# A change to a kernel

A Trainium2 kernel in raw Bass. Each change is traced through the code before it is run; then its result is given, and at the end why.

## The inputs

The reference program's inputs, by name, type and shape:

~~~text
L0_attn_x: float32 [1, 1024, 512]
L0_attn_wq_a: float32 [128, 512]
L0_attn_q_a_ln_w: float32 [128]
L0_attn_wq_b: float32 [4096, 128]
L0_attn_wkv_a: float32 [96, 512]
L0_attn_kv_a_ln_w: float32 [32]
L0_attn_wkv_b: float32 [6144, 32]
L0_attn_wo: float32 [512, 4096]
L0_ffn_gate_w: int32 [1376, 512]
L0_ffn_gate_s: float32 [1]
L0_ffn_up_w: int32 [1376, 512]
L0_ffn_up_s: float32 [1]
L0_ffn_down_w: int32 [512, 1376]
L0_ffn_down_s: float32 [1]
L0_c: float32 [1, 512]
L0_wmod: float32 [512, 3072]
~~~

## The kernel

This version passes the check below. Parts that the changes do not touch are left out, as marked.

~~~python
import concourse.bass as bass
from concourse import mybir
from concourse.alu_op_type import AluOpType as ALU
from contextlib import ExitStack, contextmanager
import math
import numpy as np
F32 = mybir.dt.float32
F32R = mybir.dt.float32r
BF16 = mybir.dt.bfloat16
I32 = mybir.dt.int32
ACT = mybir.ActivationFunctionType
AX = mybir.AxisListType
P = 128
S, D, H = 1024, 512, 32
R, L, HALF = 128, 32, 32
NOPE, VD = 64, 128
I = 1376
G, HG = 8, 4
KR = 2 * HALF + L
KD = D // P
NS = S // P
QB = 512
NQB = S // QB
NC, IT = I // P, I % P
EPS_RMS, EPS_LN = 1e-6, 1e-5
FLOOR = 0.25
MASKED = -1e30
STEPS = [(qb, kt) for qb in range(NQB) for kt in range((qb + 1) * QB // P)]
NSTEP = len(STEPS)
def softmax_scale():
    m = 0.1 * math.log(128.0) + 1.0
    return (NOPE + 2 * HALF) ** -0.5 * m * m
def width(qb, kt):
    return min(QB, (qb + 1) * QB - kt * P)
class Count:
    def __init__(self, handle):
        self.h, self.n = handle, 0
    def inc(self, ins, k=1):
        ins.then_inc(self.h, k)
        self.n += k
        return self.n
def build(nc, t, out):
    pe, act, dve, pool, sp = nc.tensor, nc.scalar, nc.vector, nc.gpsimd, nc.sync
    top = ExitStack()
    with top:
        def sem(name):
            return Count(top.enter_context(nc.semaphore(name)))
        def sb(name, shape, dt=F32, where=top):
            return where.enter_context(nc.sbuf_tensor(name, shape, dt))
        s_seen = [sem("s_seen_pool"), sem("s_seen_sp")]
        def wait(eng, s, value):
            eng.wait_ge(s.h, value)
            if not isinstance(value, int) and eng in (sp, pool):
                eng.sem_inc(s_seen[eng is sp].h, 1)
        PS = top.enter_context(nc.psum_tensor("PS", [P, 8, 512], F32))
        ident = sb("ident", [P, P])
        ones = sb("ones", [P, P])
        gate_a = sb("gate_a", [P, D])
        gate_b = sb("gate_b", [P, D])
        lnq = sb("lnq", [P, 1])
# ... lines 61 to 71 left out
        def barrier():
            nc.all_engine_barrier()
# ... lines 74 to 78 left out
        s_const.inc(pool.affine_select(out=ident[:], in_=ident[:], compare_op=ALU.not_equal, fill=1.0,
                                       base=0, pattern=[[-1, P]], channel_multiplier=1))
        with ExitStack() as shared:
            KH = sb("KH", [P, S], F32R, shared)
            KL = sb("KL", [P, S], F32R, shared)
            V = sb("V", [P, NS, L], F32, shared)
            QNH = sb("QNH", [P, S], F32R, shared)
            QNL = sb("QNL", [P, S], F32R, shared)
            cos = sb("cos", [P, S], F32, shared)
            sin = sb("sin", [P, S], F32, shared)
# ... lines 89 to 104 left out
    PS, ident, mv, stats, rstd, mod_col, eps = (sh[k] for k in ("PS", "ident", "mv", "stats", "rstd", "mod_col", "eps"))
# ... lines 106 to 125 left out
        hf, d = divmod(n, KD)
# ... lines 127 to 130 left out
        cols = slice(hf * 512, hf * 512 + 512)
# ... lines 132 to 142 left out
def phase_inputs(nc, t, c, sb, sem, wait, sh):
    pe, act, dve, pool, sp = nc.tensor, nc.scalar, nc.vector, nc.gpsimd, nc.sync
    g = lambda k: sh[k]
    PS, ident, ones, KH, KL, V, QNH, QNL, cos, sin = map(g, ("PS", "ident", "ones", "KH", "KL", "V", "QNH", "QNL", "cos", "sin"))
    gate_a, gate_b, lnq, lnkv, ffn_s, mod_col, eps = map(g, (
        "gate_a", "gate_b", "lnq", "lnkv", "ffn_s", "mod_col", "eps"))
# ... lines 149 to 152 left out
    WA = sb("WA", [P, KD, R + KR + 2 * HALF], F32, c)
    WAH = sb("WAH", [P, KD, R + KR + 2 * HALF], F32R, c)
    WAL = sb("WAL", [P, KD, R + KR + 2 * HALF], F32R, c)
# ... lines 156 to 159 left out
    KF = sb("KF", [P, S], F32, c)
# ... lines 161 to 185 left out
        last = dve.tensor_scalar(scb[:, k, :], ones[:], cT[:, 1, k:k + 1], None, ALU.mult)
# ... lines 187 to 189 left out
    ORDER = [1, 0, 4, 3, 2, 5]
    wait(pe, s_const, 5)
    wait(pe, s_scb, 1)
    for n, which in enumerate(ORDER):
# ... lines 194 to 198 left out
        if n < 4:
# ... lines 200 to 208 left out
            wait(pe, s_mc, n + 1)
        else:
            for k in range(KD):
                ins = pe.matmul(PS[:, n, :], scb[:, k, :], wm[:, b, k, :], start=(k == 0), stop=(k == KD - 1))
# ... lines 213 to 215 left out
            wait(dve, s_mc, s_mc.n)
            dst = gate_a if n == 4 else gate_b
            s_mc.inc(dve.tensor_scalar(tmp[:, 1, :], tmp[:, 0, :], -1.0, None, ALU.mult))
            wait(dve, s_mc, s_mc.n)
            s_mc.inc(dve.tensor_tensor(tmp[:, 1, :], tmp[:, 0, :], tmp[:, 1, :], ALU.max))
            wait(dve, s_mc, s_mc.n)
            s_mc.inc(dve.tensor_scalar(tmp[:, 1, :], tmp[:, 1, :], FLOOR, None, ALU.max))
            s_mc.inc(dve.tensor_scalar(tmp[:, 0, :], tmp[:, 0, :], 0.0, 2.0, ALU.is_ge, ALU.mult))
            wait(dve, s_mc, s_mc.n)
            s_mc.inc(dve.scalar_tensor_tensor(out=dst[:], in0=tmp[:, 0, :], scalar=-1.0, in1=tmp[:, 1, :],
                                              op0=ALU.add, op1=ALU.mult))
            wait(pe, s_mc, s_mc.n)
            wait(dve, s_mc, s_mc.n)
    s_wah = sem("s_wah")
    wait(act, s_wa, 16)
    s_wah.inc(act.activation(WAH[:], WA[:], ACT.Copy))
    wait(pool, s_wah, 1)
    s_wal = sem("s_wal")
    s_wal.inc(pool.tensor_tensor(WAL[:], WA[:], WAH[:].bitcast(F32), ALU.subtract))
    s_hi, s_lo, s_tr, s_full = normalise_transpose(
        nc, c, sb, sem, wait, "1", x, lambda e, st: wait(e, s_xt[st], 16), lambda e: wait(e, s_mc, 4), hH, hL,
        dict(sh, which=0))
    s_pj, s_sq, s_ss, s_rt, s_inv, s_kv = (sem(n) for n in ("s_pj", "s_sqr", "s_ss", "s_rt", "s_inv", "s_kv"))
# ... lines 239 to 241 left out
    for hf in range(2):
        cols = slice(hf * 512, hf * 512 + 512)
        wait(pe, s_lo, KD * (hf + 1))
        for bank, lo, m in ((hf, 0, R), (2 + hf, R, KR), (4 + hf, R + KR, 2 * HALF)):
            for n, (w, h) in enumerate(((WAH, hH), (WAL, hH), (WAH, hL))):
                for k in range(KD):
                    ins = pe.matmul(PS[0:m, bank, :], w[:, k, lo:lo + m], h[:, k, cols],
                                    start=(n == 0 and k == 0), stop=(n == 2 and k == KD - 1))
            s_pj.inc(ins)
    lat = slice(2 * HALF, KR)
    rot = slice(0, 2 * HALF)
    wait(dve, s_rope, 48)
    for hf in range(2):
        cols = slice(hf * 512, hf * 512 + 512)
        wait(act, s_pj, 3 * hf + 1)
        if hf:
# ... lines 258 to 262 left out
        if hf:
            wait(pe, s_rt, 2)
        s_ss.inc(pe.matmul(PS[:, 6, :], ones[:], tmp[:, 0, :], start=True, stop=True))
        wait(pe, s_sq, 2 * hf + 2)
        s_ss.inc(pe.matmul(PS[lat, 7, :], ones[lat, 0:L], tmp[lat, 1, :], start=True, stop=True))
        wait(act, s_ss, 2 * hf + 1)
        s_rt.inc(act.activation(tmp[:, 0, :], PS[:, 6, :], ACT.Sqrt, scale=1.0 / R, bias=eps[:, 0:1]))
# ... lines 270 to 276 left out
        if hf:
            wait(dve, s_kv, 2)
        s_ev.inc(dve.tensor_tensor(tmp[:, 2, :], PS[:, hf, :], tmp[:, 0, :], ALU.mult))
        wait(dve, s_ev, s_ev.n)
        s_ev.inc(dve.tensor_copy(QNH[:, cols], tmp[:, 2, :]))
        wait(dve, s_ev, s_ev.n)
        s_ev.inc(dve.tensor_tensor(QNL[:, cols], tmp[:, 2, :], QNH[:, cols].bitcast(F32), ALU.subtract))
        s_ev.inc(dve.scalar_tensor_tensor(out=KF[lat, cols], in0=PS[lat, 2 + hf, :], scalar=lnkv[lat, :],
                                          in1=tmp[lat, 1, :], op0=ALU.mult, op1=ALU.mult))
        wait(dve, s_ev, s_ev.n)
        s_ev.inc(dve.tensor_tensor(tmp[rot, 2, :], PS[rot, 2 + hf, :], cos[rot, cols], ALU.mult))
        wait(dve, s_pj, 3 * hf + 3)
        s_ev.inc(dve.tensor_tensor(tmp[rot, 0, :], PS[rot, 4 + hf, :], swap_sin[:, cols], ALU.mult))
        wait(dve, s_ev, s_ev.n)
        s_kv.inc(dve.tensor_tensor(KF[rot, cols], tmp[rot, 2, :], tmp[rot, 0, :], ALU.add))
        wait(dve, s_kv, s_kv.n)
        s_kv.inc(dve.tensor_copy(KH[0:KR, cols], KF[0:KR, cols]))
        wait(dve, s_kv, s_kv.n)
        s_kv.inc(dve.tensor_tensor(KL[0:KR, cols], KF[0:KR, cols], KH[0:KR, cols].bitcast(F32), ALU.subtract))
    s_k1 = sem("s_k1")
    s_k1.inc(dve.memset(KH[KR:KR + 1, :].bitcast(F32), 1.0))
    wait(pe, s_kv, 6)
    wait(pe, s_inv, 4)
    wait(pe, s_rt, 4)
    for kt in range(NS):
        ins = pe.transpose(PS[:, 6, kt * L:(kt + 1) * L], KF[lat, kt * P:(kt + 1) * P], ident[lat, lat])
    s_v = sem("s_v")
    s_v.inc(ins)
    wait(dve, s_v, 1)
    s_k1.inc(dve.tensor_copy(V[:].rearrange("p n l -> p (n l)"), PS[:, 6, 0:NS * L]))
    wait(dve, s_k1, 2)
def phase_attention(nc, t, c, sb, sem, wait, sh):
    pe, act, dve, pool, sp = nc.tensor, nc.scalar, nc.vector, nc.gpsimd, nc.sync
    g = lambda k: sh[k]
    PS, ident, ones, KH, KL, V, QNH, QNL, cos, sin = map(g, ("PS", "ident", "ones", "KH", "KL", "V", "QNH", "QNL", "cos", "sin"))
    lnq, attn = g("lnq"), g("attn")
    Q = sb("Q", [P, 2, 2, HG, S], F32R, c)
    WP = sb("WP", [P, 2 * P], F32, c)
    WN = sb("WN", [NOPE, HG, R], F32, c)
    WK = sb("WK", [NOPE, HG, L], F32, c)
    WF = sb("WF", [P, 3 * P], F32, c)
    WH = sb("WH", [P, 3 * P], F32R, c)
    WL = sb("WL", [P, 3 * P], F32R, c)
    RT = sb("RT", [P, 4, 512], F32, c)
    RE = sb("RE", [P, 2, 512], F32, c)
    TQ = sb("TQ", [P, 2, 3, 2, 512], F32R, c)
    PR = sb("PR", [P, 3, HG, QB], F32, c)
    NMa = sb("NMa", [P, HG, NS], F32, c)
    NMb = sb("NMb", [P, HG, NS // 2], F32, c)
    NM = sb("NM", [HG * NS, P], F32R, c)
    RD = sb("RD", [P, QB], F32, c)
    identb = sb("identb", [P, P], BF16, c)
    maskb = sb("maskb", [P, P], BF16, c)
    s_w = sem("s_w")
    s_wf = sem("s_wf")
    s_wh = sem("s_wh")
    s_wl = sem("s_wl")
    s_af = sem("s_af")
    s_ar = sem("s_ar")
    s_re = sem("s_re")
    s_th = sem("s_th")
    s_tl = sem("s_tl")
    s_q = [sem("s_q0"), sem("s_q1")]
    s_nm = sem("s_nm")
    s_nd = sem("s_nd")
    s_st = sem("s_st")
    s_p = sem("s_p")
    s_pv = sem("s_pv")
    s_o = sem("s_o")
    s_rd = sem("s_rd")
    s_mk = sem("s_mk")
    UNITS = 1 + 6 + 12 * HG + 1
    NPAIR = 2 * NSTEP
    s_mk.inc(pool.memset(identb[:], 0.0))
    s_mk.inc(pool.memset(maskb[:], 0.0))
    wait(pool, s_mk, 2)
    s_mk.inc(pool.affine_select(out=identb[:], in_=identb[:], compare_op=ALU.not_equal, fill=1.0, base=0,
                                pattern=[[-1, P]], channel_multiplier=1))
    s_mk.inc(pool.affine_select(out=maskb[:], in_=maskb[:], compare_op=ALU.is_ge, fill=MASKED, base=0,
                                pattern=[[-1, P]], channel_multiplier=1))
    wait(pe, s_mk, 4)
    dve.sem_inc(s_ar.h, 2)
    dve.sem_inc(s_o.h, 1)
    act.sem_inc(s_p.h, 2)
    pe.sem_inc(s_pv.h, 3)
    def load_weights(grp):
        s_w.inc(sp.dma_start(WP[:], t["wq_pe"][bass.ds(grp, 1)].rearrange("g p n -> (g p) n")), 16)
        s_w.inc(sp.dma_start(WN[:].rearrange("p h r -> p (h r)"),
                             t["wq_nope"][bass.ds(grp, 1)].rearrange("g p n -> (g p) n")), 16)
        s_w.inc(sp.dma_start(WK[:].rearrange("p h r -> p (h r)"),
                             t["wk"][bass.ds(grp, 1)].rearrange("g p n -> (g p) n")), 16)
    def side_units(grp, par):
        first = UNITS * grp
        work = []
        def bank(u):
            return PS[:, 6 + u % 2, :]
        def begin(u):
            wait(pe, s_ar, first + u + 1)
        def weights_pe():
            begin(0)
            wait(pe, s_w, 48 * (grp + 1))
            for h in range(HG):
                ins = pe.matmul(bank(0)[:, h * L:(h + 1) * L], WN[:, h, :], WK[:, h, :], start=True, stop=True)
            s_af.inc(ins)
            wait(dve, s_w, 48 * (grp + 1))
            wait(dve, s_wh, grp)
            wait(dve, s_wl, grp)
            s_wf.inc(dve.tensor_scalar(WF[:, 0:2 * P], WP[:], lnq[:], None, ALU.mult))
            wait(dve, s_af, first + 1)
            ins = dve.tensor_scalar(WF[:, 2 * P:], bank(0)[:, 0:HG * L], lnq[:], None, ALU.mult)
            s_ar.inc(ins)
        def weights_split():
            wait(act, s_wf, grp + 1)
            wait(act, s_ar, 2 + first + 1)
            wait(act, s_af, first)
            s_wh.inc(act.activation(WH[:], WF[:], ACT.Copy))
            wait(pool, s_wh, grp + 1)
            s_wl.inc(pool.tensor_tensor(WL[:], WF[:], WH[:].bitcast(F32), ALU.subtract))
        def project(u, block, hf):
            cols = slice(hf * 512, hf * 512 + 512)
            begin(u)
            wait(pe, s_wl, grp + 1)
            for n, (w, q) in enumerate(((WH, QNH), (WL, QNH), (WH, QNL))):
                ins = pe.matmul(bank(u), w[:, block * P:(block + 1) * P], q[:, cols], start=(n == 0), stop=(n == 2))
            s_af.inc(ins)
        def rotary(hf):
            cols = slice(hf * 512, hf * 512 + 512)
            u = 1 + 3 * hf
            half = 2 * grp + hf
            project(u, 0, hf)
            project(u + 1, 1, hf)
            wait(dve, s_af, first + u + 1)
            wait(dve, s_re, 2 * half)
            dve.tensor_tensor(RT[:, 0, :], bank(u), cos[:, cols], ALU.mult)
            s_ar.inc(dve.tensor_tensor(RT[:, 3, :], bank(u), sin[:, cols], ALU.mult))
            wait(dve, s_af, first + u + 2)
            dve.tensor_tensor(RT[:, 1, :], bank(u + 1), sin[:, cols], ALU.mult)
            ins = dve.tensor_tensor(RT[:, 2, :], bank(u + 1), cos[:, cols], ALU.mult)
            s_ar.inc(ins)
            wait(pool, s_ar, 2 + first + u + 2)
            wait(pool, s_tl, half)
            s_re.inc(pool.tensor_tensor(RE[:, 0, :], RT[:, 0, :], RT[:, 1, :], ALU.subtract))
            s_re.inc(pool.tensor_tensor(RE[:, 1, :], RT[:, 2, :], RT[:, 3, :], ALU.add))
        def split(hf):
            u = 3 + 3 * hf
            half = 2 * grp + hf
            project(u, 2, hf)
            wait(act, s_q[hf], 192 * grp)
            wait(act, s_re, 2 * half + 2)
            s_th.inc(act.activation(TQ[:, hf, 0:2, 0, :], RE[:], ACT.Copy))
            wait(act, s_af, first + u + 1)
            s_th.inc(act.activation(TQ[:, hf, 2, 0, :], bank(u), ACT.Copy))
            wait(dve, s_th, 2 * half + 2)
            s_ar.inc(dve.tensor_tensor(TQ[:, hf, 2, 1, :], bank(u), TQ[:, hf, 2, 0, :].bitcast(F32), ALU.subtract))
            wait(pool, s_th, 2 * half + 1)
            s_tl.inc(pool.tensor_tensor(TQ[:, hf, 0:2, 1, :], RE[:], TQ[:, hf, 0:2, 0, :].bitcast(F32), ALU.subtract))
            wait(sp, s_ar, first + u + 1 + 2)
            wait(sp, s_tl, half + 1)
            for h in range(HG):
                for b in range(3):
                    s_q[hf].inc(sp.dma_start(
                        Q[b * 32:(b + 1) * 32, par, :, h, hf * 512:(hf + 1) * 512].bitcast(F32),
                        TQ[h * 32:(h + 1) * 32, hf, b, :, :].bitcast(F32)), 16)
        order = [(h, qt, 0) for qt in range(NS // 2) for h in range(HG)]
        order += [(h, qt, part) for qt in range(NS // 2, NS) for h in range(HG) for part in range(2)]
        def max_unit(u, h, qt, part):
            begin(u)
            wait(pe, s_q[qt * P // 512], 192 * (grp + 1))
            lo = part * 512
            n = min(512, (qt + 1) * P - lo)
            diagonal = (qt + 1) * P == lo + n
            ins = pe.matmul(bank(u)[:, 0:n], Q[0:KR, par, 0, h, qt * P:(qt + 1) * P], KH[0:KR, lo:lo + n],
                            start=True, stop=not diagonal)
            if diagonal:
                ins = pe.matmul(bank(u)[:, n - P:n], identb[:], maskb[:], start=False, stop=True)
            s_af.inc(ins)
            wait(dve, s_af, first + u + 1)
            dst = NMb[:, h, qt - NS // 2:qt - NS // 2 + 1] if part else NMa[:, h, qt:qt + 1]
            s_ar.inc(dve.tensor_reduce(dst, bank(u)[:, 0:n], axis=AX.X, op=ALU.max, negate=True))
        def rows():
            wait(dve, s_ar, 2 + first + UNITS - 1)
            s_nm.inc(dve.tensor_tensor(NMa[:, :, NS // 2:], NMa[:, :, NS // 2:], NMb[:], ALU.min))
            begin(UNITS - 1)
            wait(pe, s_nm, grp + 1)
            s_af.inc(pe.transpose(bank(UNITS - 1)[0:HG * NS, 0:P], NMa[:].rearrange("p h n -> p (h n)"), ident[:]))
            wait(dve, s_af, first + UNITS)
            wait(dve, s_nd, 16 * grp)
            ins = dve.tensor_copy(NM[:], bank(UNITS - 1)[0:HG * NS, 0:P])
            s_ar.inc(ins)
            wait(sp, s_ar, 2 + first + UNITS)
            s_nd.inc(sp.dma_start(Q[KR:KR + 1, par, 0, :, :].rearrange("p h (n q) -> p (h n) q", q=P).bitcast(F32),
                                  NM[:].bitcast(F32)), 16)
        work = [(0, weights_pe), (1, weights_split), (2, lambda: rotary(0)), (3, lambda: split(0)),
                (3, lambda: rotary(1)), (4, lambda: split(1))]
        for n, (h, qt, part) in enumerate(order):
            step = 4 if n < 3 else 5 + (n - 3) * 5 // (len(order) - 3)
            work.append((step, lambda u=7 + n, h=h, qt=qt, part=part: max_unit(u, h, qt, part)))
        work.append((10, rows))
        return work
    def scores(grp, par, s):
        qb, kt = STEPS[s]
        w = width(qb, kt)
        q0 = (qb + 1) * QB - w
        diagonal = kt * P >= qb * QB
        for p in range(2):
            pair = NPAIR * grp + 2 * s + p
            wait(pe, s_p, pair + 1)
            if s == 0 and p == 0:
                wait(pe, s_nd, 16 * (grp + 1))
            for h in (2 * p, 2 * p + 1):
                dst = PS[:, h, 0:w]
                ks = slice(kt * P, (kt + 1) * P)
                pe.matmul(dst, KH[0:KR + 1, ks], Q[0:KR + 1, par, 0, h, q0:q0 + w], start=True, stop=False)
                pe.matmul(dst, KL[0:KR, ks], Q[0:KR, par, 0, h, q0:q0 + w], start=False, stop=False)
                ins = pe.matmul(dst, KH[0:KR, ks], Q[0:KR, par, 1, h, q0:q0 + w], start=False, stop=not diagonal)
                if diagonal:
                    ins = pe.matmul(PS[:, h, 0:P], maskb[:], identb[:], start=False, stop=True)
            s_st.inc(ins)
            wait(act, s_st, pair + 1)
            wait(act, s_pv, NSTEP * grp + s + 1)
            s_p.inc(act.activation(PR[:, s % 3, 2 * p:2 * p + 2, 0:w], PS[:, 2 * p:2 * p + 2, 0:w], ACT.Exp))
    def values(grp, s):
        qb, kt = STEPS[s]
        w = width(qb, kt)
        wait(pe, s_p, 2 + NPAIR * grp + 2 * s + 2)
        if kt == 0:
            wait(pe, s_o, 1 + 2 * grp + qb)
        last = kt == (qb + 1) * QB // P - 1
        for bank, of in ((4, V[:, kt, :]), (5, ones[:, 0:L])):
            for h in range(HG):
                ins = pe.matmul(PS[h * L:(h + 1) * L, bank, QB - w:QB], of, PR[:, s % 3, h, 0:w],
                                start=(kt == 0), stop=last)
        s_pv.inc(ins)
    def store(grp, qb):
        wait(dve, s_pv, 3 + NSTEP * grp + (4 if qb == 0 else NSTEP))
        s_rd.inc(dve.reciprocal(RD[:], PS[:, 5, :]))
        wait(dve, s_rd, 2 * grp + qb + 1)
        s_o.inc(dve.tensor_tensor(attn[:, bass.ds(grp, 1), qb * QB:(qb + 1) * QB].rearrange("p g q -> p (g q)"),
                                  PS[:, 4, :], RD[:], ALU.mult))
    def window(grp, par, side):
        if side:
            wait(sp, s_wf, grp + 1)
            wait(sp, s_af, UNITS * grp + 1)
            load_weights(grp + 1)
        work = side_units(grp + 1, 1 - par) if side else []
        for s in range(NSTEP):
            scores(grp, par, s)
            if s > 0:
                values(grp, s - 1)
            if s == 4:
                store(grp, 0)
            for step, f in work:
                if step == s:
                    f()
        values(grp, NSTEP - 1)
        store(grp, 1)
    load_weights(0)
    for step, f in side_units(0, 0):
        f()
    with nc.Fori(0, (G - 2) // 2) as i:
        window(2 * i, 0, True)
        window(2 * i + 1, 1, True)
    window(G - 2, 0, True)
    window(G - 1, 1, False)
    for e in (act, pe):
        wait(e, s_o, 1 + 2 * G)
    wait(sp, s_nd, 16 * G)
def phase_project(nc, t, c, sb, sem, wait, sh):
    pe, act, dve, pool, sp = nc.tensor, nc.scalar, nc.vector, nc.gpsimd, nc.sync
    g = lambda k: sh[k]
    PS, attn, gate_a, x1, h2H, h2L = map(g, ("PS", "attn", "gate_a", "x1", "h2H", "h2L"))
    s_xr = sem("s_xr")
    s_xr.inc(act.dma_start(x1[:], t["x"].rearrange("(n p) d -> p n d", p=P)), 16)
    s_x1 = sem("s_x1")
    with ExitStack() as m:
        MH = sb("MH", [P, G, D], F32R, m)
        ML = sb("ML", [P, G, D], F32R, m)
        WO = sb("WO", [P, 2, HG, D], F32, m)
        WV = sb("WV", [P, 2, HG, L], F32, m)
        AH = sb("AH", [P, 2, G, P], F32R, m)
        AL = sb("AL", [P, 2, G, P], F32R, m)
        Y = sb("Y", [P, 2, D], F32, m)
        s_wo = [sem("s_wo0"), sem("s_wo1")]
        s_mm, s_mh, s_ml = sem("s_mm"), sem("s_mh"), sem("s_ml")
        for grp in range(G):
            b = grp % 2
            if grp >= 2:
                wait(sp, s_mm, grp - 1)
            s_wo[b].inc(sp.dma_start(WO[:, b], t["wo"][grp].rearrange("p (h d) -> p h d", h=HG)), 16)
            s_wo[b].inc(sp.dma_start(WV[:, b], t["wv"][grp].rearrange("p (h l) -> p h l", h=HG)), 16)
            wait(pe, s_wo[b], 32 * (grp // 2 + 1))
            for h in range(HG):
                ins = pe.matmul(PS[h * L:(h + 1) * L, grp, :], WV[:, b, h, :], WO[:, b, h, :], start=True, stop=True)
            s_mm.inc(ins)
            wait(act, s_mm, grp + 1)
            s_mh.inc(act.activation(MH[:, grp, :], PS[:, grp, :], ACT.Copy))
            wait(dve, s_mh, grp + 1)
            s_ml.inc(dve.tensor_tensor(ML[:, grp, :], PS[:, grp, :], MH[:, grp, :].bitcast(F32), ALU.subtract))
        s_ah, s_al, s_y, s_yr, s_yg = (sem(n) for n in ("s_ah", "s_al", "s_y", "s_yr", "s_yg"))
        wait(pe, s_ml, G)
        wait(pool, s_xr, 16)
        pe.sem_inc(s_y.h, 2)
        pool.sem_inc(s_yg.h, 2)
        def tile(st, b):
            src = attn[:, :, bass.ds(st * P, P)]
            wait(act, s_y, st + 1)
            s_ah.inc(act.activation(AH[:, b], src, ACT.Copy))
            wait(dve, s_ah, st + 1)
            s_al.inc(dve.tensor_tensor(AL[:, b], src, AH[:, b].bitcast(F32), ALU.subtract))
            wait(pe, s_al, st + 1)
            for n, (a, w) in enumerate(((AH, MH), (AL, MH), (AH, ML))):
                for grp in range(G):
                    ins = pe.matmul(PS[:, b, :], a[:, b, grp, :], w[:, grp, :],
                                    start=(n == 0 and grp == 0), stop=(n == 2 and grp == G - 1))
            s_y.inc(ins)
            wait(dve, s_y, 2 + st + 1)
            wait(dve, s_yg, st + 1)
            s_yr.inc(dve.tensor_tensor(Y[:, b], PS[:, b, :], gate_a[:], ALU.mult))
            wait(pool, s_yr, st + 1)
            dst = x1[:, bass.ds(st, 1), :].rearrange("p n d -> p (n d)")
            s_yg.inc(pool.tensor_tensor(dst, dst, Y[:, b], ALU.add))
        with nc.Fori(0, NS // 2) as i:
            for b in range(2):
                tile(2 * i + b, b)
        for e in (pe, dve, act, sp):
            wait(e, s_yg, 2 + NS)
    nc.all_engine_barrier()
    normalise_transpose(nc, c, sb, sem, wait, "2", x1, lambda e, st: None, lambda e: None, h2H, h2L, dict(sh, which=2))
def phase_ffn(nc, t, c, sb, sem, wait, sh, out):
    pe, act, dve, pool, sp = nc.tensor, nc.scalar, nc.vector, nc.gpsimd, nc.sync
    g = lambda k: sh[k]
    PS, gate_b, x1, h2H, h2L, ffn_s, s_out = map(g, ("PS", "gate_b", "x1", "h2H", "h2L", "ffn_s", "s_out"))
    NCH = NC + 1
    hid = sh["wide"]
    hid_last = sb("hid_last", [P, S], F32, c)
    DH = sb("DH", [P, NCH, D], F32R, c)
    DL = sb("DL", [P, NCH, D], F32R, c)
    with ExitStack() as m:
        WI = sb("WI", [P, 2, 2, KD, P], I32, m)
        WH = sb("FWH", [P, 2, 2, KD, P], F32R, m)
        WL = sb("FWL", [P, 2, 2, KD, P], F32R, m)
        DI = sb("DI", [P, 2, D], I32, m)
        SG = sb("SG", [P, S], F32, m)
        s_w = [sem("s_fw0"), sem("s_fw1")]
        s_h, s_l, s_dl, s_g, s_u, s_sg, s_hid = (sem(n) for n in ("s_fh", "s_fl", "s_fd", "s_fg", "s_fu", "s_sg", "s_hid"))
        for s, n in ((s_l, 2), (s_dl, 2), (s_hid, 2), (s_u, 2)):
            dve.sem_inc(s.h, n)
        def chunk(ch, b, m_=P):
            lo = ch * P
            wait(sp, s_l, ch + 1)
            wait(sp, s_dl, ch + 1)
            turn = (ch - b) // 2 if isinstance(ch, int) else None
            for w, name in ((0, "gate_w"), (1, "up_w")):
                s_w[b].inc(sp.dma_start(WI[:, b, w, :, 0:m_], t[name][:, :, bass.ds(lo, m_)]), 16)
            s_w[b].inc(sp.dma_start(DI[0:m_, b, :], t["down_w"][bass.ds(lo, m_), :]), 16)
            return turn
        def chunk_work(ch, turn, b, m_=P):
            wait(act, s_w[b], 48 * (turn + 1))
            wait(act, s_u, ch + 1)
            s_h.inc(act.activation(WH[:, b, :, :, 0:m_], WI[:, b, :, :, 0:m_], ACT.Copy))
            wait(dve, s_h, 2 * ch + 1)
            s_l.inc(dve.tensor_tensor(WL[:, b, :, :, 0:m_], WI[:, b, :, :, 0:m_], WH[:, b, :, :, 0:m_].bitcast(F32), ALU.subtract))
            dh = DH[0:m_, bass.ds(ch, 1), :].rearrange("p c d -> p (c d)")
            dl = DL[0:m_, bass.ds(ch, 1), :].rearrange("p c d -> p (c d)")
            s_h.inc(act.activation(dh, DI[0:m_, b, :], ACT.Copy))
            wait(dve, s_h, 2 * ch + 2)
            s_dl.inc(dve.tensor_tensor(dl, DI[0:m_, b, :], dh.bitcast(F32), ALU.subtract))
            wait(pe, s_l, 2 + ch + 1)
            wait(pe, s_hid, ch + 1)
            for w, s in ((0, s_g), (1, s_u)):
                for hf in range(2):
                    for n, (a, h) in enumerate(((WH, h2H), (WL, h2H), (WH, h2L))):
                        for k in range(KD):
                            ins = pe.matmul(PS[0:m_, 4 * b + 2 * w + hf, :], a[:, b, w, k, 0:m_],
                                            h[:, k, hf * 512:(hf + 1) * 512],
                                            start=(n == 0 and k == 0), stop=(n == 2 and k == KD - 1))
                s.inc(ins)
            wait(act, s_g, ch + 1)
# ... lines 655 to 675 left out
    HH = sb("HH", [P, 2, NCH, P], F32R, c)
    HL = sb("HL", [P, 2, NCH, P], F32R, c)
    Y = sb("Y2", [P, 2, D], F32, c)
    OT = sb("OT", [P, 2, D], F32, c)
    s_hh, s_hl, s_y, s_yr, s_ot = (sem(n) for n in ("s_hh", "s_hl", "s_y2", "s_yr2", "s_ot"))
    pe.sem_inc(s_y.h, 2)
    s_st = [sem("s_store0"), sem("s_store1")]
# ... lines 683 to 686 left out
    def tile(st, i, b):
        wait(act, s_y, st + 1)
        for m_, ch in ((P, slice(0, NC)), (IT, slice(NC, NC + 1))):
# ... lines 690 to 692 left out
            s_hh.inc(act.activation(dst, src, ACT.Copy))
            wait(dve, s_hh, 2 * st + (1 if m_ == P else 2))
            s_hl.inc(dve.tensor_tensor(dst_lo, src, dst.bitcast(F32), ALU.subtract))
        wait(pe, s_hl, 2 * st + 2)
# ... lines 697 to 705 left out
        s_yr.inc(dve.scalar_tensor_tensor(out=Y[:, b], in0=PS[:, b, :], scalar=ffn_s[:, 2:3], in1=gate_b[:],
                                          op0=ALU.mult, op1=ALU.mult))
        wait(pool, s_yr, 2 + st + 1)
        wait(pool, s_st[b], 16 * (i + 1))
        s_ot.inc(pool.tensor_tensor(OT[:, b], x1[:, bass.ds(st, 1), :].rearrange("p n d -> p (n d)"), Y[:, b], ALU.add))
        wait(sp, s_ot, 2 + st + 1)
# ... lines 712 to 715 left out
    for b in range(2):
        wait(sp, s_st[b], 16 * (NS // 2 + 1))
    nc.all_engine_barrier()
def rotary_tables():
    dim, base, factor, orig = 2 * HALF, 10000.0, 128.0, 1024
    def corr(r):
        return dim * math.log(orig / (r * 2 * math.pi)) / (2 * math.log(base))
    low, high = max(math.floor(corr(32.0)), 0), min(math.ceil(corr(1.0)), dim - 1)
    hi = high + 0.001 if low == high else float(high)
    ramp = np.clip((np.arange(dim // 2, dtype=np.float32) - low) / (hi - low), 0.0, 1.0)
    keep = 1.0 - ramp
    extra = 1.0 / base ** (np.arange(0, dim, 2, dtype=np.float32) / dim)
    inv = extra / factor * (1.0 - keep) + extra * keep
    freqs = np.outer(np.arange(S, dtype=np.float32), inv)
    return np.cos(freqs).astype(np.float32), np.sin(freqs).astype(np.float32)
def kernel(**inputs):
# ... lines 732 to 741 left out
    t = {
# ... lines 743 to 748 left out
        "ffn_s": np.tile(np.concatenate([a["L0_ffn_gate_s"], a["L0_ffn_up_s"], a["L0_ffn_down_s"]]), (P, 1)),
        "cos": np.tile(cosT, (4, 1)),
        "sin": np.tile(sinT, (4, 1)),
# ... lines 752 to 763 left out
    for name, v in t.items():
        v = np.ascontiguousarray(v)
        arrays["in_" + name] = v
        aps[name] = nc.dram_tensor("in_" + name, v.shape, mybir.dt.from_np(v.dtype), kind="ExternalInput").ap()
    out = nc.dram_tensor("out_0", (S, D), F32, kind="ExternalOutput").ap()
# ... lines 769 to 772 left out
~~~

## The check

Each version is built for the chip and then run in the instruction-level simulator with its race detector on. The run must end, and the outputs must be finite and agree with the reference within bounds. A version can fail by a data race, a semaphore race, a deadlock, NaN or inf, wrong values, a read of memory that it has not written, or a refusal by the build. The simulator fills memory that was never written with NaN and refuses most reads of bytes that still belong to an earlier tile.

## Change 1, to the kernel above

~~~diff
--- before.py
+++ after.py
@@ -319,7 +319,7 @@
     WL = sb("WL", [P, 3 * P], F32R, c)
     RT = sb("RT", [P, 4, 512], F32, c)
     RE = sb("RE", [P, 2, 512], F32, c)
-    TQ = sb("TQ", [P, 2, 3, 2, 512], F32R, c)
+    TQ = sb("TQ", [P, 3, 2, S], F32R, c)
     PR = sb("PR", [P, 3, HG, QB], F32, c)
     NMa = sb("NMa", [P, HG, NS], F32, c)
     NMb = sb("NMb", [P, HG, NS // 2], F32, c)
@@ -336,7 +336,7 @@
     s_re = sem("s_re")
     s_th = sem("s_th")
     s_tl = sem("s_tl")
-    s_q = [sem("s_q0"), sem("s_q1")]
+    s_q = [sem(f"s_q{h}") for h in range(HG)]
     s_nm = sem("s_nm")
     s_nd = sem("s_nd")
     s_st = sem("s_st")
@@ -345,7 +345,10 @@
     s_o = sem("s_o")
     s_rd = sem("s_rd")
     s_mk = sem("s_mk")
-    UNITS = 1 + 6 + 12 * HG + 1
+    UQ = 1 + 3 * NQB
+    UM = HG * (NS + NS // 2) + 1
+    UNITS = UQ + UM
+    unit_of = {}
     NPAIR = 2 * NSTEP
     s_mk.inc(pool.memset(identb[:], 0.0))
     s_mk.inc(pool.memset(maskb[:], 0.0))
@@ -357,190 +360,227 @@
     wait(pe, s_mk, 4)
     dve.sem_inc(s_ar.h, 2)
     dve.sem_inc(s_o.h, 1)
+    pool.sem_inc(s_wl.h, 1)
+    pool.sem_inc(s_re.h, 1)
+    pool.sem_inc(s_tl.h, 1)
+    sp.sem_inc(s_nd.h, 16)
+    for h in range(HG):
+        sp.sem_inc(s_q[h].h, 48)
     act.sem_inc(s_p.h, 2)
     pe.sem_inc(s_pv.h, 3)
+    pe.sem_inc(s_st.h, NPAIR)
     def load_weights(grp):
         s_w.inc(sp.dma_start(WP[:], t["wq_pe"][bass.ds(grp, 1)].rearrange("g p n -> (g p) n")), 16)
         s_w.inc(sp.dma_start(WN[:].rearrange("p h r -> p (h r)"),
                              t["wq_nope"][bass.ds(grp, 1)].rearrange("g p n -> (g p) n")), 16)
         s_w.inc(sp.dma_start(WK[:].rearrange("p h r -> p (h r)"),
                              t["wk"][bass.ds(grp, 1)].rearrange("g p n -> (g p) n")), 16)
-    def side_units(grp, par):
-        first = UNITS * grp
-        work = []
-        def bank(u):
-            return PS[:, 6 + u % 2, :]
-        def begin(u):
-            wait(pe, s_ar, first + u + 1)
-        def weights_pe():
-            begin(0)
+    def send_queries(grp, par):
+        wait(sp, s_tl, 1 + 2 * (grp + 1))
+        if not isinstance(grp, int) or grp > 1:
+            wait(sp, s_st, NPAIR + NPAIR * (grp - 1))
+        for h in range(HG):
+            for b in range(3):
+                s_q[h].inc(sp.dma_start(Q[b * 32:(b + 1) * 32, par, :, h, :].bitcast(F32),
+                                        TQ[h * 32:(h + 1) * 32, b, :, :].bitcast(F32)), 16)
+    class Side:
+        def __init__(self, first, parity):
+            self.first, self.parity, self.at = first, parity, 0
+        def take(self):
+            n, u = self.first + self.at, (self.parity + self.at) % 2
+            self.at += 1
+            wait(pe, s_ar, n + 1)
+            return n, PS[:, 6 + u, :]
+    def queries(side, grp):
+        def weights():
+            n, bank = side.take()
+            unit_of["weights"] = side.at
             wait(pe, s_w, 48 * (grp + 1))
             for h in range(HG):
-                ins = pe.matmul(bank(0)[:, h * L:(h + 1) * L], WN[:, h, :], WK[:, h, :], start=True, stop=True)
+                ins = pe.matmul(bank[:, h * L:(h + 1) * L], WN[:, h, :], WK[:, h, :], start=True, stop=True)
             s_af.inc(ins)
             wait(dve, s_w, 48 * (grp + 1))
-            wait(dve, s_wh, grp)
-            wait(dve, s_wl, grp)
+            wait(dve, s_wl, 1 + grp)
             s_wf.inc(dve.tensor_scalar(WF[:, 0:2 * P], WP[:], lnq[:], None, ALU.mult))
-            wait(dve, s_af, first + 1)
-            ins = dve.tensor_scalar(WF[:, 2 * P:], bank(0)[:, 0:HG * L], lnq[:], None, ALU.mult)
-            s_ar.inc(ins)
-        def weights_split():
+            wait(dve, s_af, n + 1)
+            s_ar.inc(dve.tensor_scalar(WF[:, 2 * P:], bank[:, 0:HG * L], lnq[:], None, ALU.mult))
             wait(act, s_wf, grp + 1)
-            wait(act, s_ar, 2 + first + 1)
-            wait(act, s_af, first)
+            wait(act, s_ar, 2 + n + 1)
             s_wh.inc(act.activation(WH[:], WF[:], ACT.Copy))
             wait(pool, s_wh, grp + 1)
             s_wl.inc(pool.tensor_tensor(WL[:], WF[:], WH[:].bitcast(F32), ALU.subtract))
-        def project(u, block, hf):
+        def project(block, hf):
             cols = slice(hf * 512, hf * 512 + 512)
-            begin(u)
-            wait(pe, s_wl, grp + 1)
-            for n, (w, q) in enumerate(((WH, QNH), (WL, QNH), (WH, QNL))):
-                ins = pe.matmul(bank(u), w[:, block * P:(block + 1) * P], q[:, cols], start=(n == 0), stop=(n == 2))
+            n, bank = side.take()
+            wait(pe, s_wl, 1 + grp + 1)
+            for k, (w, q) in enumerate(((WH, QNH), (WL, QNH), (WH, QNL))):
+                ins = pe.matmul(bank, w[:, block * P:(block + 1) * P], q[:, cols], start=(k == 0), stop=(k == 2))
             s_af.inc(ins)
-        def rotary(hf):
+            return n, bank
+        def even(hf):
             cols = slice(hf * 512, hf * 512 + 512)
-            u = 1 + 3 * hf
+            n, bank = project(0, hf)
+            wait(dve, s_af, n + 1)
+            wait(dve, s_re, 2 * (2 * grp + hf) + 1)
+            dve.tensor_tensor(RT[:, 0, :], bank, cos[:, cols], ALU.mult)
+            s_ar.inc(dve.tensor_tensor(RT[:, 3, :], bank, sin[:, cols], ALU.mult))
+        def odd(hf):
+            cols = slice(hf * 512, hf * 512 + 512)
             half = 2 * grp + hf
-            project(u, 0, hf)
-            project(u + 1, 1, hf)
-            wait(dve, s_af, first + u + 1)
-            wait(dve, s_re, 2 * half)
-            dve.tensor_tensor(RT[:, 0, :], bank(u), cos[:, cols], ALU.mult)
-            s_ar.inc(dve.tensor_tensor(RT[:, 3, :], bank(u), sin[:, cols], ALU.mult))
-            wait(dve, s_af, first + u + 2)
-            dve.tensor_tensor(RT[:, 1, :], bank(u + 1), sin[:, cols], ALU.mult)
-            ins = dve.tensor_tensor(RT[:, 2, :], bank(u + 1), cos[:, cols], ALU.mult)
-            s_ar.inc(ins)
-            wait(pool, s_ar, 2 + first + u + 2)
-            wait(pool, s_tl, half)
+            n, bank = project(1, hf)
+            wait(dve, s_af, n + 1)
+            dve.tensor_tensor(RT[:, 1, :], bank, sin[:, cols], ALU.mult)
+            s_ar.inc(dve.tensor_tensor(RT[:, 2, :], bank, cos[:, cols], ALU.mult))
+            wait(pool, s_ar, 2 + n + 1)
+            wait(pool, s_tl, half + 1)
             s_re.inc(pool.tensor_tensor(RE[:, 0, :], RT[:, 0, :], RT[:, 1, :], ALU.subtract))
             s_re.inc(pool.tensor_tensor(RE[:, 1, :], RT[:, 2, :], RT[:, 3, :], ALU.add))
         def split(hf):
-            u = 3 + 3 * hf
+            cols = slice(hf * 512, hf * 512 + 512)
             half = 2 * grp + hf
-            project(u, 2, hf)
-            wait(act, s_q[hf], 192 * grp)
-            wait(act, s_re, 2 * half + 2)
-            s_th.inc(act.activation(TQ[:, hf, 0:2, 0, :], RE[:], ACT.Copy))
-            wait(act, s_af, first + u + 1)
-            s_th.inc(act.activation(TQ[:, hf, 2, 0, :], bank(u), ACT.Copy))
+            n, bank = project(2, hf)
+            if hf == 0:
+                for h in range(HG):
+                    wait(act, s_q[h], 48 * (grp + 1))
+            wait(act, s_re, 1 + 2 * half + 2)
+            s_th.inc(act.activation(TQ[:, 0:2, 0, cols], RE[:], ACT.Copy))
+            wait(act, s_af, n + 1)
+            s_th.inc(act.activation(TQ[:, 2, 0, cols], bank, ACT.Copy))
             wait(dve, s_th, 2 * half + 2)
-            s_ar.inc(dve.tensor_tensor(TQ[:, hf, 2, 1, :], bank(u), TQ[:, hf, 2, 0, :].bitcast(F32), ALU.subtract))
+            s_ar.inc(dve.tensor_tensor(TQ[:, 2, 1, cols], bank, TQ[:, 2, 0, cols].bitcast(F32), ALU.subtract))
             wait(pool, s_th, 2 * half + 1)
-            s_tl.inc(pool.tensor_tensor(TQ[:, hf, 0:2, 1, :], RE[:], TQ[:, hf, 0:2, 0, :].bitcast(F32), ALU.subtract))
-            wait(sp, s_ar, first + u + 1 + 2)
-            wait(sp, s_tl, half + 1)
-            for h in range(HG):
-                for b in range(3):
-                    s_q[hf].inc(sp.dma_start(
-                        Q[b * 32:(b + 1) * 32, par, :, h, hf * 512:(hf + 1) * 512].bitcast(F32),
-                        TQ[h * 32:(h + 1) * 32, hf, b, :, :].bitcast(F32)), 16)
-        order = [(h, qt, 0) for qt in range(NS // 2) for h in range(HG)]
-        order += [(h, qt, part) for qt in range(NS // 2, NS) for h in range(HG) for part in range(2)]
-        def max_unit(u, h, qt, part):
-            begin(u)
-            wait(pe, s_q[qt * P // 512], 192 * (grp + 1))
+            wait(pool, s_ar, 2 + n + 1)
+            s_tl.inc(pool.tensor_tensor(TQ[:, 0:2, 1, cols], RE[:], TQ[:, 0:2, 0, cols].bitcast(F32), ALU.subtract))
+        return [(0.22, weights), (0.34, lambda: even(0)), (0.37, lambda: odd(0)), (0.50, lambda: even(1)),
+                (0.53, lambda: odd(1)), (0.62, lambda: split(0)), (0.74, lambda: split(1))]
+    def maxima(side, grp, par):
+        def part_of(h, qt, part):
+            n, bank = side.take()
+            wait(pe, s_q[h], 48 * (grp + 2))
             lo = part * 512
-            n = min(512, (qt + 1) * P - lo)
-            diagonal = (qt + 1) * P == lo + n
-            ins = pe.matmul(bank(u)[:, 0:n], Q[0:KR, par, 0, h, qt * P:(qt + 1) * P], KH[0:KR, lo:lo + n],
+            w = min(512, (qt + 1) * P - lo)
+            diagonal = (qt + 1) * P == lo + w
+            ins = pe.matmul(bank[:, 0:w], Q[0:KR, par, 0, h, qt * P:(qt + 1) * P], KH[0:KR, lo:lo + w],
                             start=True, stop=not diagonal)
             if diagonal:
-                ins = pe.matmul(bank(u)[:, n - P:n], identb[:], maskb[:], start=False, stop=True)
+                ins = pe.matmul(bank[:, w - P:w], identb[:], maskb[:], start=False, stop=True)
             s_af.inc(ins)
-            wait(dve, s_af, first + u + 1)
+            wait(dve, s_af, n + 1)
             dst = NMb[:, h, qt - NS // 2:qt - NS // 2 + 1] if part else NMa[:, h, qt:qt + 1]
-            s_ar.inc(dve.tensor_reduce(dst, bank(u)[:, 0:n], axis=AX.X, op=ALU.max, negate=True))
+            s_ar.inc(dve.tensor_reduce(dst, bank[:, 0:w], axis=AX.X, op=ALU.max, negate=True))
+        def combine():
+            wait(dve, s_ar, 2 + side.first + side.at)
+            s_nm.inc(dve.tensor_tensor(NMa[:, :, NS // 2:], NMa[:, :, NS // 2:], NMb[:], ALU.min))
         def rows():
-            wait(dve, s_ar, 2 + first + UNITS - 1)
-            s_nm.inc(dve.tensor_tensor(NMa[:, :, NS // 2:], NMa[:, :, NS // 2:], NMb[:], ALU.min))
-            begin(UNITS - 1)
+            n, bank = side.take()
             wait(pe, s_nm, grp + 1)
-            s_af.inc(pe.transpose(bank(UNITS - 1)[0:HG * NS, 0:P], NMa[:].rearrange("p h n -> p (h n)"), ident[:]))
-            wait(dve, s_af, first + UNITS)
-            wait(dve, s_nd, 16 * grp)
-            ins = dve.tensor_copy(NM[:], bank(UNITS - 1)[0:HG * NS, 0:P])
-            s_ar.inc(ins)
-            wait(sp, s_ar, 2 + first + UNITS)
+            s_af.inc(pe.transpose(bank[0:HG * NS, 0:P], NMa[:].rearrange("p h n -> p (h n)"), ident[:]))
+            wait(dve, s_af, n + 1)
+            wait(dve, s_nd, 16 * (grp + 1))
+            s_ar.inc(dve.tensor_copy(NM[:], bank[0:HG * NS, 0:P]))
+            wait(sp, s_ar, 2 + n + 1)
             s_nd.inc(sp.dma_start(Q[KR:KR + 1, par, 0, :, :].rearrange("p h (n q) -> p (h n) q", q=P).bitcast(F32),
                                   NM[:].bitcast(F32)), 16)
-        work = [(0, weights_pe), (1, weights_split), (2, lambda: rotary(0)), (3, lambda: split(0)),
-                (3, lambda: rotary(1)), (4, lambda: split(1))]
-        for n, (h, qt, part) in enumerate(order):
-            step = 4 if n < 3 else 5 + (n - 3) * 5 // (len(order) - 3)
-            work.append((step, lambda u=7 + n, h=h, qt=qt, part=part: max_unit(u, h, qt, part)))
-        work.append((10, rows))
-        return work
-    def scores(grp, par, s):
+        parts = [(h, qt, part) for h in range(HG) for qt in range(NS) for part in range(1 + qt * P // 512)]
+        cost = [120 + min(512, (qt + 1) * P - part * 512) for _, qt, part in parts]
+        begin, end = 0.12, 0.88
+        work = []
+        for k, (h, qt, part) in enumerate(parts):
+            work.append((begin + (end - begin) * sum(cost[:k]) / sum(cost), lambda h=h, qt=qt, part=part: part_of(h, qt, part)))
+        return work + [(end + 0.01, combine), (end + 0.03, rows)]
+    def scores(grp, par, s, p):
         qb, kt = STEPS[s]
         w = width(qb, kt)
         q0 = (qb + 1) * QB - w
         diagonal = kt * P >= qb * QB
-        for p in range(2):
-            pair = NPAIR * grp + 2 * s + p
-            wait(pe, s_p, pair + 1)
-            if s == 0 and p == 0:
-                wait(pe, s_nd, 16 * (grp + 1))
-            for h in (2 * p, 2 * p + 1):
-                dst = PS[:, h, 0:w]
-                ks = slice(kt * P, (kt + 1) * P)
-                pe.matmul(dst, KH[0:KR + 1, ks], Q[0:KR + 1, par, 0, h, q0:q0 + w], start=True, stop=False)
-                pe.matmul(dst, KL[0:KR, ks], Q[0:KR, par, 0, h, q0:q0 + w], start=False, stop=False)
-                ins = pe.matmul(dst, KH[0:KR, ks], Q[0:KR, par, 1, h, q0:q0 + w], start=False, stop=not diagonal)
-                if diagonal:
-                    ins = pe.matmul(PS[:, h, 0:P], maskb[:], identb[:], start=False, stop=True)
-            s_st.inc(ins)
-            wait(act, s_st, pair + 1)
-            wait(act, s_pv, NSTEP * grp + s + 1)
-            s_p.inc(act.activation(PR[:, s % 3, 2 * p:2 * p + 2, 0:w], PS[:, 2 * p:2 * p + 2, 0:w], ACT.Exp))
-    def values(grp, s):
+        pair = NPAIR * grp + 2 * s + p
+        wait(pe, s_p, pair + 1)
+        if s == 0 and p == 0:
+            wait(pe, s_nd, 16 * (grp + 2))
+        ks = slice(kt * P, (kt + 1) * P)
+        for h in (2 * p, 2 * p + 1):
+            dst = PS[:, h, 0:w]
+            pe.matmul(dst, KH[0:KR + 1, ks], Q[0:KR + 1, par, 0, h, q0:q0 + w], start=True, stop=False)
+            pe.matmul(dst, KL[0:KR, ks], Q[0:KR, par, 0, h, q0:q0 + w], start=False, stop=False)
+            ins = pe.matmul(dst, KH[0:KR, ks], Q[0:KR, par, 1, h, q0:q0 + w], start=False, stop=not diagonal)
+            if diagonal:
+                ins = pe.matmul(PS[:, h, 0:P], maskb[:], identb[:], start=False, stop=True)
+        s_st.inc(ins)
+        wait(act, s_st, NPAIR + pair + 1)
+        wait(act, s_pv, NSTEP * grp + s + 1)
+        s_p.inc(act.activation(PR[:, s % 3, 2 * p:2 * p + 2, 0:w], PS[:, 2 * p:2 * p + 2, 0:w], ACT.Exp))
+    def values(grp, s, bank):
         qb, kt = STEPS[s]
         w = width(qb, kt)
-        wait(pe, s_p, 2 + NPAIR * grp + 2 * s + 2)
-        if kt == 0:
-            wait(pe, s_o, 1 + 2 * grp + qb)
-        last = kt == (qb + 1) * QB // P - 1
-        for bank, of in ((4, V[:, kt, :]), (5, ones[:, 0:L])):
-            for h in range(HG):
-                ins = pe.matmul(PS[h * L:(h + 1) * L, bank, QB - w:QB], of, PR[:, s % 3, h, 0:w],
-                                start=(kt == 0), stop=last)
-        s_pv.inc(ins)
+        if bank == 4:
+            wait(pe, s_p, 2 + NPAIR * grp + 2 * s + 2)
+            if kt == 0:
+                wait(pe, s_o, 1 + 2 * grp + qb)
+        for h in range(HG):
+            ins = pe.matmul(PS[h * L:(h + 1) * L, bank, QB - w:QB], V[:, kt, :] if bank == 4 else ones[:, 0:L],
+                            PR[:, s % 3, h, 0:w], start=(kt == 0), stop=(kt == (qb + 1) * QB // P - 1))
+        if bank == 5:
+            s_pv.inc(ins)
     def store(grp, qb):
         wait(dve, s_pv, 3 + NSTEP * grp + (4 if qb == 0 else NSTEP))
         s_rd.inc(dve.reciprocal(RD[:], PS[:, 5, :]))
         wait(dve, s_rd, 2 * grp + qb + 1)
         s_o.inc(dve.tensor_tensor(attn[:, bass.ds(grp, 1), qb * QB:(qb + 1) * QB].rearrange("p g q -> p (g q)"),
                                   PS[:, 4, :], RD[:], ALU.mult))
-    def window(grp, par, side):
-        if side:
-            wait(sp, s_wf, grp + 1)
-            wait(sp, s_af, UNITS * grp + 1)
-            load_weights(grp + 1)
-        work = side_units(grp + 1, 1 - par) if side else []
-        for s in range(NSTEP):
-            scores(grp, par, s)
+    def window(grp, par, with_maxima, with_queries):
+        side = Side(UQ + UNITS * (grp + 1), UQ % 2)
+        work = []
+        if with_queries:
+            wait(sp, s_wf, grp + 2)
+            wait(sp, s_af, UQ + UNITS * grp + unit_of["weights"])
+        if with_maxima:
+            send_queries(grp + 1, 1 - par)
+            work += maxima(side, grp + 1, 1 - par)
+        if with_queries:
+            load_weights(grp + 2)
+            work += queries(side, grp + 2)
+        work.sort(key=lambda x: x[0])
+        total = sum(width(*STEPS[s]) for s in range(NSTEP))
+        done = 0.0
+        for s in range(NSTEP + 1):
+            parts = []
+            if s < NSTEP:
+                parts += [(3 * width(*STEPS[s]) / 8, lambda p=p: scores(grp, par, s, p)) for p in range(2)]
             if s > 0:
-                values(grp, s - 1)
+                parts += [(width(*STEPS[s - 1]) / 8, lambda b=b: values(grp, s - 1, b)) for b in (4, 5)]
+            for cost, f in parts:
+                if s == NSTEP and f is parts[0][1]:
+                    while work:
+                        run(work)
+                f()
+                done += cost / total
+                while work and work[0][0] <= done:
+                    run(work)
             if s == 4:
                 store(grp, 0)
-            for step, f in work:
-                if step == s:
-                    f()
-        values(grp, NSTEP - 1)
         store(grp, 1)
+    def run(work):
+        work.pop(0)[1]()
     load_weights(0)
-    for step, f in side_units(0, 0):
+    first = Side(0, 0)
+    for _, f in queries(first, 0):
         f()
+    send_queries(0, 0)
+    ahead = Side(UQ, UQ % 2)
+    wait(sp, s_wf, 1)
+    load_weights(1)
+    work = maxima(ahead, 0, 0) + queries(ahead, 1)
+    work.sort(key=lambda x: x[0])
+    while work:
+        run(work)
     with nc.Fori(0, (G - 2) // 2) as i:
-        window(2 * i, 0, True)
-        window(2 * i + 1, 1, True)
-    window(G - 2, 0, True)
-    window(G - 1, 1, False)
+        window(2 * i, 0, True, True)
+        window(2 * i + 1, 1, True, True)
+    window(G - 2, 0, True, False)
+    window(G - 1, 1, False, False)
     for e in (act, pe):
         wait(e, s_o, 1 + 2 * G)
-    wait(sp, s_nd, 16 * G)
+    wait(sp, s_nd, 16 * (G + 1))
 def phase_project(nc, t, c, sb, sem, wait, sh):
     pe, act, dve, pool, sp = nc.tensor, nc.scalar, nc.vector, nc.gpsimd, nc.sync
     g = lambda k: sh[k]
~~~

### Trace

1. The diff in order.
- `TQ` becomes `[P, 3, 2, S]`.
- `s_q` becomes four semaphores, one per head.
- `UQ`, `UM`, `UNITS` and `unit_of` replace the constant `UNITS`.
- Starting increments are added to `s_wl`, `s_re`, `s_tl` (1 each), `s_nd` (16), `s_q[h]` (48) and `s_st` (`NPAIR`).
- `side_units` is replaced by `send_queries`, `Side`, `queries` (weights, even, odd, split) and `maxima` (parts, combine, rows), using banks 6 and 7.
- `scores` takes one pair `p`, and `values` takes one bank, 4 or 5.
- `window` runs maxima for grp+1 and queries for grp+2, sorted by fraction. The prologue runs `queries(first, 0)`, `send_queries(0, 0)`, then a merged list for groups 0 and 1.
- The final `s_nd` wait becomes `16 * (G + 1)`.

2. Space and shapes. The old `TQ` takes 2*3*2*512*4 = 24576 bytes per partition, and the new one 3*2*1024*4 = 24576. There is no growth. The DMA destination `Q[b*32:(b+1)*32, par, :, h, :]` is [32, 2, 1024], as is the source `TQ[h*32:(h+1)*32, b, :, :]`. Partitions come from dim 0 only. `RE[:]` is [128, 2, 512], and `TQ[:, 0:2, 0, cols]` matches it.

3. Unit counts. `UQ` = 1 + 3*2 = 7, and `queries` takes 1 + 2 + 2 + 2 = 7 units. `UM` = 4*(8+4)+1 = 49. The parts per head are 4*1 + 4*2 = 12, so 48 plus the one in `rows` gives 49. `UNITS` = 56. Every unit gives one `s_ar` increment, counting `even` (on its second op) and `odd`. The first `Side(0, 0)` ends with unit 6 on bank 6. `Side(UQ, 1)` begins with unit 7 on bank 7. Since 56 is even, the starting parity stays 1. These numbers agree.

4. Bank reuse. `wait(pe, s_ar, n + 1)` with the starting 2 requires n-1 finished units, so unit n-2, the last user of the same bank, is evacuated. Closed by that wait.

5. Prologue, group 0, `weights`. PE takes n=0, waits for `s_ar` >= 1 (it holds 2) and `s_w` >= 48. DVE waits for `s_wl` >= 1, given by `pool.sem_inc(s_wl.h, 1)`. ACT waits for `s_wf` >= 1 and `s_ar` >= 3, which DVE supplies. Pool waits for `s_wh` >= 1 and raises `s_wl` to 2. PE's `project` wants `1 + grp + 1` = 2. This unit runs.

6. `even(0)`, n=1. DVE waits for `s_af` >= 2 and `s_re` >= 1, and the starting increment is 1. It writes RT rows 0 and 3; `s_ar` reaches 4.
`odd(0)`, n=2, half=0. DVE writes RT rows 1 and 2; `s_ar` reaches 5. Pool waits for `s_ar` >= 5, then `wait(pool, s_tl, half + 1)`, that is 1, met by `pool.sem_inc(s_tl.h, 1)`. Pool writes both halves of `RE` and raises `s_re` from 1 to 3.

7. `even(1)`, n=3. PE needs `s_ar` >= 4, which is there. DVE waits for `s_re` >= 2*1+1 = 3, which `odd(0)` gave. RT reuse is therefore safe, and `s_ar` becomes 6.

8. `odd(1)`, n=4, half=1. PE and DVE proceed and `s_ar` becomes 7. Pool waits for `s_ar` >= 7, which is met, then for `s_tl` >= 2. Who raises `s_tl` from 1 to 2? The only incrementing line besides the starting one is in `split`: `s_tl.inc(pool.tensor_tensor(TQ[:, 0:2, 1, cols], RE[:], ...))`. That is a Pool instruction. The returned list places it as `(0.50, even(1)), (0.53, odd(1)), (0.62, split(0)), (0.74, split(1))`, and the prologue walks that list as it stands: `for _, f in queries(first, 0): f()`. So Pool meets the wait for 2 before it reaches the instruction that raises the count to 2.

9. Can another engine or an earlier instruction fill the count? Before `odd(1)` Pool has issued only the masks, the starting increments, the `WL` subtract and the two `RE` operations of half 0. None besides the starting one touches `s_tl`. `send_queries` waits on `s_tl` but never raises it. The old order was rotary(0), split(0), rotary(1), split(1), so each `s_tl` increment stood ahead of the wait that needed it. The Trainium skill's PSUM page states that GpSimdE's queue is strict FIFO. The wait stands ahead in Pool's own stream, so the later subtract cannot pass it.

10. Is the wait needless, so that some path skips it? It has no condition around it. It protects the single `RE` buffer, whose half-0 contents are still to be read by `split(0)`, so the cyclic need is real: half 1 may not overwrite `RE` until `split(0)` reads it, and `split(0)` is queued behind half 1.

11. What the other engines do. ACT in `split(0)` waits for `s_q[h]` >= 48 (starting value) and `s_re` >= 1+0+2 = 3, so it writes `TQ` and `s_th` goes to 1, then 2. DVE writes the third block's low part. `split(1)` on ACT waits for `s_re` >= 5, while Pool is stopped with `s_re` at 3. SP in `send_queries(0, 0)` waits for `s_tl` >= 3. PE's maxima wait for `s_q[h]` >= 96, with DMAs never sent. Everything stops.

12. Remaining places, briefly.
- `s_st` in `send_queries(grp)` asks for `NPAIR + NPAIR*(grp-1)`, i.e. all scores of group grp-2, the last readers of that `Q` parity; this holds.
- `unit_of["weights"]` is overwritten by the `ahead` list, whose sort order equals that of the windows; the count matches.
- `s_nd` with start 16 is asked for `16*(grp+2)` by `scores` and `16*(G+1)` at the end; consistent. The DMA page's rule that a DMA semaphore be 0 at first DMA use is bent by the starting increments on `s_nd` and `s_q`. Both are ordered on SP before their DMAs, and the thresholds include them.
- The merged lists for later groups keep odd(1) before split(0), so the same stop would recur.

13. Weighing. No operand or space fault stands before this point, and the work up to `odd(1)` is ordered by waits. The stop at `wait(pool, s_tl, 2)` occurs on every schedule, in the prologue, before any attention output. The forecast is a deadlock: Pool waits for its own later increment.

Verdict before the run: it deadlocks (chance of passing: 2 in 100).

### Result

The version deadlocked.

~~~text
DeadlockException: Deadlock detected!
simulate(): machine quiescent with 21 timeline(s) still parked — deadlock:
  core 0 I-621: parked on SemWait { wait: SyncWait { sync_type: semaphore, id: 153, ant_name: Some("s_tl"), wait_mode: sem_ge_imm, wait_value: Some(2), wait_reg: None }, receive_overhead_ns: 35 }
  core 0 I-647: parked on SemWait { wait: SyncWait { sync_type: semaphore, id: 151, ant_name: Some("s_re"), wait_mode: sem_ge_imm, wait_value: Some(5), wait_reg: None }, receive_overhead_ns: 8 }
  core 0 I-651: parked on SemWait { wait: SyncWait { sync_type: semaphore, id: 152, ant_name: Some("s_th"), wait_mode: sem_ge_imm, wait_value: Some(4), wait_reg: None }, receive_overhead_ns: 7 }
  core 0 I-656: parked on SemWait { wait: SyncWait { sync_type: semaphore, id: 153, ant_name: Some("s_tl"), wait_mode: sem_ge_imm, wait_value: Some(3), wait_reg: None }, receive_overhead_ns: 0 }
  core 0 I-674: parked on SemWait { wait: SyncWait { sync_type: semaphore, id: 154, ant_name: Some("s_q0"), wait_mode: sem_ge_imm, wait_value: Some(96), wait_reg: None }, receive_overhead_ns: 29 }
[cut]
~~~

## Trying a fix

Steps 8 to 10 found it: I-621 is Pool's `wait(pool, s_tl, half + 1)` in `odd(1)`, wanting 2 while `s_tl` holds 1. The other parked waits, `s_re` 5, `s_th` 4, `s_tl` 3 and `s_q0` 96, follow from it. `split(0)` has to precede `odd(1)` in the list and by fraction.

~~~diff
--- before.py
+++ after.py
@@ -452,6 +452,6 @@
             wait(pool, s_ar, 2 + n + 1)
             s_tl.inc(pool.tensor_tensor(TQ[:, 0:2, 1, cols], RE[:], TQ[:, 0:2, 0, cols].bitcast(F32), ALU.subtract))
-        return [(0.22, weights), (0.34, lambda: even(0)), (0.37, lambda: odd(0)), (0.50, lambda: even(1)),
-                (0.53, lambda: odd(1)), (0.62, lambda: split(0)), (0.74, lambda: split(1))]
+        return [(0.22, weights), (0.34, lambda: even(0)), (0.37, lambda: odd(0)), (0.46, lambda: split(0)),
+                (0.58, lambda: even(1)), (0.61, lambda: odd(1)), (0.74, lambda: split(1))]
     def maxima(side, grp, par):
         def part_of(h, qt, part):
~~~

Pool now raises `s_tl` to 2 in `split(0)` before `odd(1)` waits for it, in the prologue and in every window. Units are numbered by `take`, so the total stays 7, bank parity holds, and the `weights` position is the same in `ahead` and the windows. `split(0)` needs only `s_q[h]` sends issued at the window's start. The remaining risk is a later race or count error that the stop hid; a recount of the semaphores finds none. Chance of passing: 86 in 100.

The patched version passed the check.

The run confirms that the stop is gone and that nothing it hid fails the check; the patched version was not run on a chip. The patch cures the fault. Placing `split(0)` ahead of `even(1)` too is more order than `odd(1)` needs. "in every window" is too wide: the last two take no queries. "needs only `s_q[h]` sends" is false: `split(0)` also waits for `s_wl`, `s_re` and `s_af`.

## Why change 1 failed

The rule comes from the code: an engine's stream must not wait on a count that only its own later instruction raises. The earlier passing kernel ran `rotary(0)`, `split(0)`, `rotary(1)`, which put each Pool subtract of `split` ahead of the `wait(pool, s_tl, half)` that counted it.

A chip would hang too: the PSUM page calls the GpSimdE queue strict FIFO, and the wait precedes its increment in that stream. Not run.

The trace in hindsight. The forecast was right, and by the true cause. Step 8 decided it, with step 9 ruling out any other source of the count.

Step 10 is too broad in "`split(0)` is queued behind half 1" as a reason for the stop: only its Pool subtract is held by the stopped wait. Its PE, ACT and DVE parts run; step 11 itself says so of ACT and DVE. Step 9's "only" leaves out what Pool issued in earlier phases; none of that touches `s_tl`, which is made in this phase.

The recounted values stand: 7, 49 and 56 units, and `s_ar` at 7 after `odd(1)`.

The failing run settles nothing about the later windows; the patched version ran through them and passed. It keeps the starting increments on `s_nd` and `s_q` noted in step 12; on a chip they remain open. No step that decided the case rested on left-out lines.

To carry over. When a change reorders a list of closures that issue to several engines, walk each engine's stream through the new order and check that the count each wait asks for can be reached without an instruction that stands later in the same stream.
